# Causal mask for the self-attention scores: split between TensorE mask matmuls and ScalarE writes into the score banks

A Trainium2 kernel in raw Bass, reviewed for correctness before it was run.

## The reference

~~~python
import numpy as np
import jax
import jax.numpy as jnp
def _softmax(x, axis=-1):
    return jax.nn.softmax(x, axis=axis)
def _gelu(x):
    return jax.nn.gelu(x, approximate=True)
def _silu(x):
    return jax.nn.silu(x)
def _sigmoid(x):
    return jax.nn.sigmoid(x)
def _layernorm(x, axis=-1, eps=1e-05):
    m = jnp.mean(x, axis=axis, keepdims=True)
    v = jnp.var(x, axis=axis, keepdims=True)
    return (x - m) / jnp.sqrt(v + eps)
def _scatter_add(tgt, idx, src, axis=0):
    return tgt.at[idx].add(src)
def _segment_sum(src, seg, n):
    return jax.ops.segment_sum(src, seg, n)
kernel_name = 'mk_decoder_preln_d1_seqx_r8_e365d6'
def setup_inputs(seed: int=0):
    np.random.seed(seed)
    _w = jnp.asarray
    def _rec_inputs():
        import jax
        import jax.numpy as jnp
        _rk = jax.random.key(seed)
        x = -0.0005207 + 1.001 * jax.random.normal(jax.random.fold_in(_rk, 1), (8, 128, 512), jnp.float32)
        _lenS = 128 - jax.random.randint(jax.random.fold_in(_rk, 7), (8,), 0, max(1, 128 // 4) + 1, jnp.int32)
        _lenS2 = 128 - jax.random.randint(jax.random.fold_in(_rk, 8), (8,), 0, max(1, 128 // 4) + 1, jnp.int32)
        _ctx_4096P = jax.random.normal(jax.random.fold_in(_rk, 11), (8, 16, 512), jnp.float32)
        _ctx_4096c = jax.random.dirichlet(jax.random.fold_in(_rk, 511), 0.3 * jnp.ones((16,), jnp.float32), (8, 128))
        _ctx_4096t = jnp.einsum('bsk,bkd->bsd', _ctx_4096c, _ctx_4096P)
        _ctx_4096t = _ctx_4096t * jax.lax.rsqrt(jnp.mean(jnp.square(_ctx_4096t)) + 1e-12) * 0.953939
        ctx_4096 = -0.00010331 + 0.999899 * (_ctx_4096t + 0.3 * jax.random.normal(jax.random.fold_in(_rk, 611), (8, 128, 512), jnp.float32))
        return (x, ctx_4096)
    x, ctx_4096 = _rec_inputs()
    def _L0_attn_setup():
        import math
        import jax, jax.numpy as jnp
        import numpy as np
        B, T, E = (2, 256, 512)
        H, HKV = (32, 8)
        DH = E // H
        G = H // HKV
        ROPE_THETA = 500000.0
        ROPE_FACTOR = 32.0
        HI_FREQ_FACTOR = 4.0
        LO_FREQ_FACTOR = 1.0
        ORIG_CTX = 1024
        def _rope_cos_sin(t_len):
            inv_freq = 1.0 / ROPE_THETA ** (jnp.arange(0, DH, 2, dtype=jnp.float32) / DH)
            wavelen = 2.0 * math.pi / inv_freq
            cut_lo = ORIG_CTX / HI_FREQ_FACTOR
            cut_hi = ORIG_CTX / LO_FREQ_FACTOR
            inv_freq = jnp.where(wavelen > cut_hi, inv_freq / ROPE_FACTOR, inv_freq)
            smooth = (ORIG_CTX / wavelen - LO_FREQ_FACTOR) / (HI_FREQ_FACTOR - LO_FREQ_FACTOR)
            smoothed = (1.0 - smooth) * inv_freq / ROPE_FACTOR + smooth * inv_freq
            is_medium = ~(wavelen < cut_hi) & ~(wavelen > cut_lo)
            inv_freq = jnp.where(is_medium, smoothed, inv_freq)
            pos = jnp.arange(t_len, dtype=jnp.float32)
            freqs = pos[:, None] * inv_freq[None, :]
            emb = jnp.concatenate([freqs, freqs], axis=-1)
            return (jnp.cos(emb), jnp.sin(emb))
        def _rotate_half(x):
            x1, x2 = jnp.split(x, 2, axis=-1)
            return jnp.concatenate([-x2, x1], axis=-1)
        key = jax.random.key(seed)
        kx, kq, kk, kv, ko = jax.random.split(key, 5)
        w = lambda k, shape: jax.random.normal(k, shape, jnp.float32) * 0.02
        return {'x': jax.random.normal(kx, (B, T, E), jnp.float32), 'Wq': w(kq, (E, E)), 'Wk': w(kk, (HKV * DH, E)), 'Wv': w(kv, (HKV * DH, E)), 'Wo': w(ko, (E, E))}
    _L0_attn_all = _L0_attn_setup()
    _L0_attn_in = {k: v for k, v in _L0_attn_all.items() if k in ('Wq', 'Wk', 'Wv', 'Wo')}
    del _L0_attn_all
    def _L0_xattn_setup():
        import jax, jax.numpy as jnp
        import numpy as np
        import math
        HIDDEN = 512
        N_HEADS = 32
        HEAD_DIM = 128
        N_KV_HEADS = 4
        N_GROUPS = N_HEADS // N_KV_HEADS
        key = jax.random.key(seed)
        ks = jax.random.split(key, 6)
        B, NL, S = (8, 64, 512)
        latents = jax.random.normal(ks[0], (B, NL, HIDDEN), dtype=jnp.float32)
        context = jax.random.normal(ks[1], (B, S, HIDDEN), dtype=jnp.float32)
        scale = 1.0 / math.sqrt(HIDDEN)
        Wq = jax.random.normal(ks[2], (HIDDEN, N_HEADS * HEAD_DIM), dtype=jnp.float32) * scale
        Wk = jax.random.normal(ks[3], (HIDDEN, N_KV_HEADS * HEAD_DIM), dtype=jnp.float32) * scale
        Wv = jax.random.normal(ks[4], (HIDDEN, N_KV_HEADS * HEAD_DIM), dtype=jnp.float32) * scale
        Wo = jax.random.normal(ks[5], (N_HEADS * HEAD_DIM, HIDDEN), dtype=jnp.float32) * scale
        return {'latents': latents, 'context': context, 'Wq': Wq, 'Wk': Wk, 'Wv': Wv, 'Wo': Wo}
    _L0_xattn_all = _L0_xattn_setup()
    _L0_xattn_in = {k: v for k, v in _L0_xattn_all.items() if k in ('Wq', 'Wk', 'Wv', 'Wo')}
    del _L0_xattn_all
    def _L0_ffn_setup():
        import jax, jax.numpy as jnp
        import numpy as np
        HID, INT, LAT, NE, K = (512, 1024, 256, 8, 2)
        LN_EPS = 1e-05
        def _layernorm(x, gamma, beta):
            mu = jnp.mean(x, axis=-1, keepdims=True)
            var = jnp.var(x, axis=-1, keepdims=True)
            return (x - mu) * jax.lax.rsqrt(var + LN_EPS) * gamma + beta
        key = jax.random.key(seed)
        ks = jax.random.split(key, 8)
        s = lambda d: 1.0 / np.sqrt(d)
        return {'hidden_states': jax.random.normal(ks[0], (4, 256, HID), jnp.float32), 'gate_w': jax.random.normal(ks[1], (HID, NE), jnp.float32) * s(HID), 'up_w': jax.random.normal(ks[2], (HID, INT), jnp.float32) * s(HID), 'down_w': jax.random.normal(ks[3], (INT, HID), jnp.float32) * s(INT), 'fc1_w': jax.random.normal(ks[4], (HID, LAT), jnp.float32) * s(HID), 'fc2_w': jax.random.normal(ks[5], (LAT, HID), jnp.float32) * s(LAT), 'expert_w': jax.random.normal(ks[6], (LAT, LAT), jnp.float32), 'ln_gamma': jnp.ones((HID,), jnp.float32), 'ln_beta': jnp.zeros((HID,), jnp.float32)}
    _L0_ffn_all = _L0_ffn_setup()
    _L0_ffn_in = {k: v for k, v in _L0_ffn_all.items() if k in ('gate_w', 'up_w', 'down_w', 'fc1_w', 'fc2_w', 'expert_w', 'ln_gamma', 'ln_beta')}
    del _L0_ffn_all
    return {'x': x, 'ctx_4096': ctx_4096, 'L0_attn_Wq': _L0_attn_in['Wq'], 'L0_attn_Wk': _L0_attn_in['Wk'], 'L0_attn_Wv': _L0_attn_in['Wv'], 'L0_attn_Wo': _L0_attn_in['Wo'], 'L0_xattn_Wq': _L0_xattn_in['Wq'], 'L0_xattn_Wk': _L0_xattn_in['Wk'], 'L0_xattn_Wv': _L0_xattn_in['Wv'], 'L0_xattn_Wo': _L0_xattn_in['Wo'], 'L0_ffn_gate_w': _L0_ffn_in['gate_w'], 'L0_ffn_up_w': _L0_ffn_in['up_w'], 'L0_ffn_down_w': _L0_ffn_in['down_w'], 'L0_ffn_fc1_w': _L0_ffn_in['fc1_w'], 'L0_ffn_fc2_w': _L0_ffn_in['fc2_w'], 'L0_ffn_expert_w': _L0_ffn_in['expert_w'], 'L0_ffn_ln_gamma': _L0_ffn_in['ln_gamma'], 'L0_ffn_ln_beta': _L0_ffn_in['ln_beta']}
def reference(x, ctx_4096, L0_attn_Wq, L0_attn_Wk, L0_attn_Wv, L0_attn_Wo, L0_xattn_Wq, L0_xattn_Wk, L0_xattn_Wv, L0_xattn_Wo, L0_ffn_gate_w, L0_ffn_up_w, L0_ffn_down_w, L0_ffn_fc1_w, L0_ffn_fc2_w, L0_ffn_expert_w, L0_ffn_ln_gamma, L0_ffn_ln_beta):
    import jax
    import jax.numpy as jnp
    def _L0_attn_ref(x, Wq, Wk, Wv, Wo):
        import math
        import jax, jax.numpy as jnp
        import numpy as np
        B, T, E = (2, 256, 512)
        H, HKV = (32, 8)
        DH = E // H
        G = H // HKV
        ROPE_THETA = 500000.0
        ROPE_FACTOR = 32.0
        HI_FREQ_FACTOR = 4.0
        LO_FREQ_FACTOR = 1.0
        ORIG_CTX = 1024
        def _rope_cos_sin(t_len):
            inv_freq = 1.0 / ROPE_THETA ** (jnp.arange(0, DH, 2, dtype=jnp.float32) / DH)
            wavelen = 2.0 * math.pi / inv_freq
            cut_lo = ORIG_CTX / HI_FREQ_FACTOR
            cut_hi = ORIG_CTX / LO_FREQ_FACTOR
            inv_freq = jnp.where(wavelen > cut_hi, inv_freq / ROPE_FACTOR, inv_freq)
            smooth = (ORIG_CTX / wavelen - LO_FREQ_FACTOR) / (HI_FREQ_FACTOR - LO_FREQ_FACTOR)
            smoothed = (1.0 - smooth) * inv_freq / ROPE_FACTOR + smooth * inv_freq
            is_medium = ~(wavelen < cut_hi) & ~(wavelen > cut_lo)
            inv_freq = jnp.where(is_medium, smoothed, inv_freq)
            pos = jnp.arange(t_len, dtype=jnp.float32)
            freqs = pos[:, None] * inv_freq[None, :]
            emb = jnp.concatenate([freqs, freqs], axis=-1)
            return (jnp.cos(emb), jnp.sin(emb))
        def _rotate_half(x):
            x1, x2 = jnp.split(x, 2, axis=-1)
            return jnp.concatenate([-x2, x1], axis=-1)
        b, t, _ = x.shape
        q = (x @ Wq.T).reshape(b, t, H, DH).transpose(0, 2, 1, 3)
        k = (x @ Wk.T).reshape(b, t, HKV, DH).transpose(0, 2, 1, 3)
        v = (x @ Wv.T).reshape(b, t, HKV, DH).transpose(0, 2, 1, 3)
        cos, sin = _rope_cos_sin(t)
        cos = cos.astype(x.dtype)[None, None]
        sin = sin.astype(x.dtype)[None, None]
        q = q * cos + _rotate_half(q) * sin
        k = k * cos + _rotate_half(k) * sin
        qg = q.reshape(b, HKV, G, t, DH)
        scores = jnp.einsum('bhgtd,bhkd->bhgtk', qg.astype(jnp.float32), k.astype(jnp.float32)) / math.sqrt(DH)
        causal = jnp.tril(jnp.ones((t, t), dtype=bool))
        scores = jnp.where(causal[None, None, None], scores, jnp.finfo(jnp.float32).min)
        attn = jax.nn.softmax(scores, axis=-1).astype(x.dtype)
        ctx = jnp.einsum('bhgtk,bhkd->bhgtd', attn, v)
        out = ctx.reshape(b, H, t, DH).transpose(0, 2, 1, 3).reshape(b, t, E)
        return out @ Wo.T
    def _L0_xattn_ref(latents, context, Wq, Wk, Wv, Wo):
        import jax, jax.numpy as jnp
        import numpy as np
        import math
        HIDDEN = 512
        N_HEADS = 32
        HEAD_DIM = 128
        N_KV_HEADS = 4
        N_GROUPS = N_HEADS // N_KV_HEADS
        b, q_len, _ = latents.shape
        kv_len = q_len + context.shape[1]
        hidden_states = jnp.concatenate([context, latents], axis=1)
        q = (latents @ Wq).reshape(b, q_len, N_KV_HEADS, N_GROUPS, HEAD_DIM)
        k = (hidden_states @ Wk).reshape(b, kv_len, N_KV_HEADS, HEAD_DIM)
        v = (hidden_states @ Wv).reshape(b, kv_len, N_KV_HEADS, HEAD_DIM)
        scale = 1.0 / math.sqrt(HEAD_DIM)
        scores = jnp.einsum('bqhgd,bkhd->bhgqk', q, k) * scale
        attn = jax.nn.softmax(scores.astype(jnp.float32), axis=-1).astype(q.dtype)
        out = jnp.einsum('bhgqk,bkhd->bqhgd', attn, v)
        out = out.reshape(b, q_len, N_HEADS * HEAD_DIM)
        return out @ Wo
    def _L0_ffn_ref(hidden_states, gate_w, up_w, down_w, fc1_w, fc2_w, expert_w, ln_gamma, ln_beta):
        import jax, jax.numpy as jnp
        import numpy as np
        HID, INT, LAT, NE, K = (512, 1024, 256, 8, 2)
        LN_EPS = 1e-05
        def _layernorm(x, gamma, beta):
            mu = jnp.mean(x, axis=-1, keepdims=True)
            var = jnp.var(x, axis=-1, keepdims=True)
            return (x - mu) * jax.lax.rsqrt(var + LN_EPS) * gamma + beta
        logits = jnp.einsum('bsh,he->bse', hidden_states, gate_w)
        routing_weights, selected_experts = jax.lax.top_k(logits, K)
        h = jax.nn.relu(jnp.einsum('bsh,hi->bsi', hidden_states, up_w)) ** 2
        shared_out = jnp.einsum('bsi,ih->bsh', h, down_w)
        x_latent = jnp.einsum('bsh,hl->bsl', hidden_states, fc1_w)
        expert_out = jnp.einsum('bsl,lm->bsm', x_latent, expert_w)
        moe_out = expert_out * jnp.sum(routing_weights, axis=-1, keepdims=True)
        routed_out = jnp.einsum('bsl,lh->bsh', moe_out, fc2_w)
        return _layernorm(shared_out + routed_out, ln_gamma, ln_beta)
    x = x + _L0_attn_ref(_layernorm(x, axis=-1), L0_attn_Wq, L0_attn_Wk, L0_attn_Wv, L0_attn_Wo)
    x = x + _L0_xattn_ref(_layernorm(x, axis=-1), ctx_4096, L0_xattn_Wq, L0_xattn_Wk, L0_xattn_Wv, L0_xattn_Wo)
    x = x + _L0_ffn_ref(_layernorm(x, axis=-1), L0_ffn_gate_w, L0_ffn_up_w, L0_ffn_down_w, L0_ffn_fc1_w, L0_ffn_fc2_w, L0_ffn_expert_w, L0_ffn_ln_gamma, L0_ffn_ln_beta)
    return x
_drawn_inputs = setup_inputs
def setup_inputs(seed=0):
    import zlib
    import numpy as np
    out = dict(_drawn_inputs(seed))
    spreads = {'L0_ffn_ln_gamma': (1.0, 0.2), 'L0_ffn_ln_beta': (0.0, 0.1)}
    factors = {'L0_attn_Wq': 6.91, 'L0_attn_Wk': 5.791}
    for name, (base, spread) in spreads.items():
        noise = np.random.default_rng([zlib.crc32(name.encode()), seed]).standard_normal(out[name].shape)
        drawn = base * np.exp(spread * noise) if base else spread * noise
        out[name] = jnp.asarray(drawn.astype(out[name].dtype))
    for name, factor in factors.items():
        out[name] = (out[name] * factor).astype(out[name].dtype)
    return out
~~~

## The kernel before

This version passed the check below.

Parts that the change does not touch are left out, as marked.

~~~python
from contextlib import ExitStack
import numpy as np
import concourse.bass as bass
from concourse import mybir
F32 = mybir.dt.float32
F32R = mybir.dt.float32r
ALU = mybir.AluOpType
ACT = mybir.ActivationFunctionType
AX = mybir.AxisListType
P = 128
NB = 8
D = 512
KC = D // P
EPS = 1e-5
SH, SKV, SD = 32, 8, 16
SG = SH // SKV
S_SCALE = 1.0 / float(np.sqrt(SD))
MASKED = -float(2.0 ** 126)
XH, XKV, XD = 32, 4, 128
XG = XH // XKV
KEYS = 2 * P
X_SCALE = 1.0 / float(np.sqrt(XD))
DUOS = NB * XG // 2
PB = XG // 2
INT, LAT, NE = 1024, 256, 8
IC, LC = INT // P, LAT // P
KB = 1024
def decoder_layer(nc, x, ctx, s_wq, s_wk, s_wv, s_wo, x_wq, x_wk, x_wv, x_wo, gate_w, up_w, down_w,
                  fc1_w, fc2_w, expert_w, gamma, beta, rope, out):
    with ExitStack() as stack:
        def sem(name):
            return stack.enter_context(nc.semaphore(name))
# ... lines 33 to 38 left out
        def sb(name, region, kb, shape, dt=F32):
            return nc.alloc_sbuf_tensor_at(name, [P, *shape], dt, offset=at[region] + int(kb * KB))
        def f32(ap):
            return ap.bitcast(F32)
        x_res = sb("x_res", "X", 0, [NB, D])
        ident = sb("ident", "C", 0, [P])
        ident_r = sb("ident_r", "C", 0.5, [P], F32R)
        rope_t = sb("rope_t", "C", 1, [4 * SD])
        stats = sb("stats", "C", 1.25, [6])
# ... lines 48 to 50 left out
        var_eps = sb("var_eps", "C", 1.5, [1])
        bd_mask = sb("bd_mask", "C", 1.53125, [SG])
        bd_half = sb("bd_half", "C", 1.9375, [2, SG])
        top8 = sb("top8", "C", 1.5625, [2, NE])
        route = sb("route", "C", 1.6875, [2])
# ... lines 56 to 62 left out
        SQl = sb("SQl", "WO", 8, [KC, D], F32R)
        SOh = sb("SOh", "WO", 16, [SG, D], F32R)
        SOl = sb("SOl", "WO", 24, [SG, D], F32R)
        XKh = sb("XKh", "Q", 0, [KC, D], F32R)
        XKl = sb("XKl", "Q", 8, [KC, D], F32R)
# ... lines 68 to 73 left out
        SLOTS = 4
# ... lines 75 to 81 left out
        PS = 4
# ... lines 83 to 88 left out
        kr = sb("kr", "ST", 4, [D])
        mask_r = sb("mask_r", "ST", 6.5, [P], F32R)
        a_nb = sb("a_nb", "ST", 7.125, [SH])
        a_sum = sb("a_sum", "ST", 7.25, [SH])
        a_rec = sb("a_rec", "ST", 7.375, [SH])
        mask_f = sb("mask_f", "ST", 7.5, [P])
        VBW = P + SD
        Vbdh = sb("Vbdh", "F", 0, [SKV * VBW], F32R)
# ... lines 97 to 117 left out
        KV = sb("KV", "KV", 0, [3, 1024], F32R)
# ... lines 119 to 143 left out
        X3h = sb("X3h", "KV", 0, [KC, KEYS], F32R)
        X3l = sb("X3l", "KV", 4, [KC, KEYS], F32R)
        gam = sb("gam", "WO", 0, [D])
        bet = sb("bet", "WO", 2, [D])
        yr = sb("yr", "WO", 12, [2, D])
        yy = sb("yy", "WO", 16, [2, D])
        yo = sb("yo", "WO", 20, [2, D])
        xb = sb("xb", "WO", 24, [2, D])
        lgT = sb("lgT", "WO", 28, [KEYS])
        logits = sb("logits", "WO", 29.25, [2, NE])
        hr = sb("hr", "O", 0, [2, D])
        hq = sb("hq", "O", 4, [2, D])
        LTh = sb("LTh", "O", 8, [LC, KEYS], F32R)
        LTl = sb("LTl", "O", 10, [LC, KEYS], F32R)
        ETh = sb("ETh", "O", 12, [LC, KEYS], F32R)
        ETl = sb("ETl", "O", 14, [LC, KEYS], F32R)
        kv_scratch = nc.dram_tensor("kv_scratch", (XKV, NB, P, 1024), F32, kind="Internal").ap()
        bank = [stack.enter_context(nc.psum_tensor(f"bank{i}", [P, 512], F32)) for i in range(8)]
        def split3(pe, dst, lh, ll, rh, rl, start, stop):
            pe.matmul(dst, lh, rh, start=start, stop=False)
            pe.matmul(dst, lh, rl, start=False, stop=False)
            return pe.matmul(dst, ll, rh, start=False, stop=stop)
        ld_x0, ld_x, ld_q, ld_kv, ld_o, ld_xk, ld_xv, ld_rope = (sem(n) for n in (
            "ld_x0", "ld_x", "ld_q", "ld_kv", "ld_o", "ld_xk", "ld_xv", "ld_rope"))
        ld_cx = [sem(f"ld_cx{i}") for i in range(4)]
        st_u = [sem(f"st_u{i}") for i in range(SLOTS)]
        g_const, g_rstd1, g_rstd, g_kbd, g_norm, g_xk, g_xv = (sem(n) for n in (
            "g_const", "g_rstd1", "g_rstd", "g_kbd", "g_norm", "g_xk", "g_xv"))
        pe_w, pe_xn, pe_ct, pe_ht, pe_qkv, pe_u, pe_qk, pe_s, pe_pt, pe_pv, pe_wo = (sem(n) for n in (
            "pe_w", "pe_xn", "pe_ct", "pe_ht", "pe_qkv", "pe_u", "pe_qk", "pe_s", "pe_pt", "pe_pv", "pe_wo"))
        a_w, a_xn, a_ct, a_ht, a_v, a_u, a_qk, a_exp, a_pt, a_o = (sem(n) for n in (
            "a_w", "a_xn", "a_ct", "a_ht", "a_v", "a_u", "a_qk", "a_exp", "a_pt", "a_o"))
        a_wog, a_xk, a_xv = sem("a_wog"), sem("a_xk"), sem("a_xv")
        v_ptl_half, v_ol_half = sem("v_ptl_half"), sem("v_ol_half")
        v_c, v_w, v_st, v_xn, v_xnl, v_ctl, v_htl, v_rt, v_qr, v_vl, v_ul, v_qkl, v_kbd, v_nb, \
            v_rec, v_ptl, v_ol, v_x2, v_st2, v_xn2 = (sem(n) for n in (
                "v_c", "v_w", "v_st", "v_xn", "v_xnl", "v_ctl", "v_htl", "v_rt", "v_qr", "v_vl", "v_ul",
                "v_qkl", "v_kbd", "v_nb", "v_rec", "v_ptl", "v_ol", "v_x2", "v_st2", "v_xn2"))
        b_ld_first = sem("b_ld_first")
        b_ld = [sem(f"b_ld{i}") for i in range(4)]
        b_kv = [sem(f"b_kv{i}") for i in range(3)]
        b_pe_q, b_pe_s, b_pe_pt, b_pe_pv, b_pe_wo = (sem(n) for n in (
            "b_pe_q", "b_pe_s", "b_pe_pt", "b_pe_pv", "b_pe_wo"))
        b_a_w, b_a_q, b_a_exp, b_a_pt, b_a_o = (sem(n) for n in (
            "b_a_w", "b_a_q", "b_a_exp", "b_a_pt", "b_a_o"))
        b_v_mx, b_v_nb, b_v_rec, b_v_pt, b_v_q, b_v_o, b_v_x = (sem(n) for n in (
            "b_v_mx", "b_v_nb", "b_v_rec", "b_v_pt", "b_v_q", "b_v_o", "b_v_x"))
        b_g_w, b_g_norm = sem("b_g_w"), sem("b_g_norm")
        ld_gate, c_ld, c_out = sem("ld_gate"), sem("c_ld"), [sem("c_out0"), sem("c_out1")]
        c_pe_x, c_pe_g, c_pe_gt, c_pe_h, c_pe_l, c_pe_e, c_pe_y = (sem(n) for n in (
            "c_pe_x", "c_pe_g", "c_pe_gt", "c_pe_h", "c_pe_l", "c_pe_e", "c_pe_y"))
        c_a_x, c_a_g, c_a_hr, c_a_h, c_a_l = (sem(n) for n in (
            "c_a_x", "c_a_g", "c_a_hr", "c_a_h", "c_a_l"))
        c_v_g0, c_v_st, c_v_xn, c_v_x, c_v_h2, c_v_h, c_v_l, c_v_r, c_v_y, c_v_n = (
            sem(n) for n in ("c_v_g0", "c_v_st", "c_v_xn", "c_v_x", "c_v_h2", "c_v_h", "c_v_l",
                             "c_v_r", "c_v_y", "c_v_n"))
        c_g_r, c_g_xb = sem("c_g_r"), sem("c_g_xb")
        W0 = XG
        WPG = 2 * XG
        ffn_chunks = (
            [(up_w[kc * P:(kc + 1) * P, n * D:(n + 1) * D], UPh[:, kc, n * D:(n + 1) * D],
              UPl[:, kc, n * D:(n + 1) * D]) for kc in range(KC) for n in range(INT // D)]
            + [(fc1_w[c * 2 * P:(c + 1) * 2 * P, :].rearrange("(k p) n -> p k n", p=P),
                F1h[:, 2 * c:2 * c + 2, :], F1l[:, 2 * c:2 * c + 2, :]) for c in range(KC // 2)]
            + [(fc2_w[c * P:(c + 1) * P, :], F2h[:, c, :], F2l[:, c, :]) for c in range(LC)]
            + [(expert_w.rearrange("(k p) n -> p k n", p=P), EXh[:, :, :], EXl[:, :, :])]
            + [(down_w[c * P:(c + 1) * P, :], DNh[:, c, :], DNl[:, c, :]) for c in range(IC)])
        NUP = KC * INT // D
        NFC = KC // 2 + LC
        NF = len(ffn_chunks)
        def wq_src(g, h):
            return x_wq.rearrange("(k p) (h n) -> h p k n", p=P, n=XD)[XG * g + h]
        def wo_src(g, h):
            return x_wo.rearrange("(h p) n -> h p n", p=XD)[XG * g + h]
        def chunk_steps(last):
            steps = [((0, 0, 1, 2, 3, 4, 5, 5)[h], "wo", h) for h in range(XG)]
            if not last:
                steps += [(17 + h, "wq", h) for h in range(XG)]
            else:
                steps += [(17 + i, "ffn", i) for i in range(NUP)]
                steps += [(22 + i - NUP, "ffn", i) for i in range(NUP, NUP + NFC)]
                steps += [(min(26 + i - NUP - NFC, DUOS), "ffn", i) for i in range(NUP + NFC, NF)]
            return sorted(steps, key=lambda step: step[0])
        def raw_view(slot, dst):
            v = raw[:, slot, :]
            if len(dst.shape) == 3:
                v = v.rearrange("p (k n) -> p k n", k=dst.shape[1])
            return v
        def targets(kind, i):
            if kind == "wo":
                return WOh[:, i, :], WOl[:, i, :]
            if kind == "wq":
                return WQh[:, i, :, :], WQl[:, i, :, :]
            return ffn_chunks[i][1:]
        WBANK = (2, 3, 4, 5, 6, 7, 5, 0, 5, 0)
        CBANK = (2, 3, 4, 5, 1, 0, 6, 1)
        QBANK = (2, 3, 5, 4)
        LN3_STEPS = (14, 16)
        U_START = [("k", 0, g, 0, 6 + g % 2) for g in range(XKV)] + [("v", 0, None, 0, 7)]
        U_BATCH = [u for b in range(NB) for u in (
            ("v", b + 1, None, 0, 1) if b < NB - 1 else ("v", 0, None, 1, 1),
            ("k", 1, b, 0, 7) if b < XKV else ("k", 0, b - XKV, 1, 7))]
        U_LAST = [("v", b, None, 1, (b + 1) % 2) for b in range(1, NB - 1)]
        U_END = [("v", NB - 1, None, 1, 1)] + [("k", 1, g, 1, 7 - g % 2) for g in range(XKV)]
        UNITS = U_START + U_BATCH[:-1] + U_LAST + U_BATCH[-1:] + U_END
        NU = len(UNITS)
        U_B0, U_E0 = len(U_START), len(UNITS) - len(U_END)
        U_L0 = U_B0 + len(U_BATCH) - 1
        LAST_STEPS = {2: U_L0, 4: U_L0 + 1, 5: U_L0 + 2, 6: U_L0 + 3, 7: U_L0 + 4}
        def stored_in(slot, count):
            return 32 * ((count - slot + SLOTS - 1) // SLOTS)
        def ctx_units(b):
            return 1 + max(n for n, (kind, i, _, part, _) in enumerate(UNITS)
                           if part == 0 and i == (b if kind == "v" else b // 4))
        block = stack.enter_context(nc.Block())
        @block.sync
        def _(sp):
            sp.dma_start(x_res[:, 0, :], x[0]).then_inc(ld_x0, 16)
            sp.dma_start(rope_t[:], rope).then_inc(ld_rope, 16)
            sp.dma_start(rawQ[:], s_wq.rearrange("(m p) n -> p m n", p=P)).then_inc(ld_q, 16)
            sp.dma_start(rawKV[:, 0, :], s_wk).then_inc(ld_kv, 16)
            sp.dma_start(rawKV[:, 1, :], s_wv).then_inc(ld_kv, 16)
            for b in range(4):
                sp.dma_start(cx[:, b, :], ctx[b]).then_inc(ld_cx[b], 16)
            sp.dma_start(rawXK[:], x_wk.rearrange("(k p) n -> p k n", p=P)).then_inc(ld_xk, 16)
            sp.dma_start(rawO[:], s_wo.rearrange("(m p) n -> p m n", p=P)).then_inc(ld_o, 16)
            sp.dma_start(rawXV[:], x_wv.rearrange("(k p) n -> p k n", p=P)).then_inc(ld_xv, 16)
            sp.dma_start(x_res[:, 1:, :], x[1:].rearrange("b t d -> t b d")).then_inc(ld_x, 16)
            for b in range(4, NB):
                sp.wait_ge(pe_ct, b - 3)
                sp.dma_start(cx[:, b - 4, :], ctx[b]).then_inc(ld_cx[b - 4], 16)
            def store_unit(n):
                kind, i, g, part, _ = UNITS[n]
                slot = n % SLOTS
                sp.wait_ge(v_ul, n + 1)
                for hl in range(2):
                    src = f32(KVst[:, slot, hl, :])
                    if kind == "k":
                        at_k = hl * KEYS + part * P
                        sp.dma_start(kv_scratch[g, 4 * i:4 * i + 4, :, at_k:at_k + P].rearrange("b p n -> p b n"),
                                     src.rearrange("p (b n) -> p b n", n=P)).then_inc(st_u[slot], 16)
                    else:
                        at_v = (2 + hl) * KEYS + part * P
# ... lines 287 to 319 left out
            def group(g, last):
# ... lines 321 to 324 left out
                for k in range(DUOS):
                    for n, (step, kind, i) in enumerate(w_loads):
                        if step == k and n >= 4:
                            sp.wait_ge(b_g_w, W0 + WPG * g + n - 3)
                            dst = targets(kind, i)[0]
                            src = (wo_src(g, i) if kind == "wo" else wq_src(g + 1, i) if kind == "wq"
                                   else ffn_chunks[i][0])
                            sp.dma_start(raw_view(n % 4, dst), src).then_inc(b_ld[n % 4], 16)
                    if k == 26 and not last:
                        first_loads(g + 1)
                    for done, gg, b in kv_loads:
# ... lines 336 to 353 left out
        def _(gp):
            gp.memset(ident[:], 0.0).then_inc(g_const, 1)
            gp.memset(mask_f[:], 0.0).then_inc(g_const, 1)
            gp.memset(bd_half[:], 1.0).then_inc(g_const, 1)
            gp.memset(half[:], -0.5).then_inc(g_const, 1)
            gp.wait_ge(g_const, 4)
            gp.affine_select(out=ident[:], in_=ident[:], compare_op=ALU.not_equal, fill=1.0, base=0,
                             pattern=[[-1, P]], channel_multiplier=1).then_inc(g_const, 1)
            gp.affine_select(out=mask_f[:], in_=mask_f[:], compare_op=ALU.is_ge, fill=MASKED, base=0,
                             pattern=[[-1, P]], channel_multiplier=1).then_inc(g_const, 1)
            def inv_std1(b):
# ... lines 365 to 368 left out
            gp.affine_select(out=bd_half[:], in_=bd_half[:], compare_op=ALU.is_ge, fill=0.0, base=0,
                             pattern=[[-64, 2], [-SD, SG]], channel_multiplier=1).then_inc(g_const, 1)
            gp.wait_ge(g_const, 7)
            gp.affine_select(out=bd_half[:], in_=bd_half[:], compare_op=ALU.is_ge, fill=0.0, base=SD - 1,
                             pattern=[[64, 2], [SD, SG]], channel_multiplier=-1).then_inc(g_const, 1)
            gp.wait_ge(g_const, 8)
            gp.tensor_tensor(bd_mask[:], bd_half[:, 0, :], bd_half[:, 1, :], ALU.add).then_inc(g_const, 1)
            def diagonal_keys(b, ms):
                for m in ms:
                    gp.wait_ge(a_qk, 2 * b + 2)
                    src = f32(KTh[:, m, :]).unsqueeze(1).to_broadcast([P, SG, P])
                    gp.tensor_tensor(Kbdh[:, m, :].rearrange("p (c k) -> p c k", c=SG), src,
                                     bd_mask[:].unsqueeze(2).to_broadcast([P, SG, P]), ALU.mult).then_inc(g_kbd, 1)
            def lo_part(src, count, dst, hi):
                gp.wait_ge(b_a_w, count)
# ... lines 384 to 386 left out
            def normalise(b, j):
                gp.wait_ge(v_rec, SKV * b + j + 1)
                pj = Pa[:, j % PS, :].rearrange("p (c k) -> p c k", c=SG)
                gp.tensor_tensor(pj, pj, a_rec[:, SG * j:SG * j + SG].unsqueeze(2).to_broadcast([P, SG, P]),
                                 ALU.mult).then_inc(g_norm, 1)
            def batch(b, last):
                for j in range(2, SKV):
                    normalise(b, j)
                    if j == 3 and b + 2 < NB:
                        inv_std1(b + 2)
                if not last:
# ... lines 398 to 420 left out
            def norm(g, k):
                gp.wait_ge(b_v_rec, DUOS * g + k + 1)
                pk = Pb[:, k % 4, :, :]
                gp.tensor_tensor(pk, pk, b_rec[:, k % 4, :].unsqueeze(2).to_broadcast([P, 2, KEYS]),
                                 ALU.mult).then_inc(b_g_norm, 1)
            def inv_std(n):
# ... lines 427 to 432 left out
            def group(g, last):
                chunks = chunk_steps(last)
                def split_weights(k):
                    for n, (step, kind, i) in enumerate(chunks):
                        if step == k:
                            hi, lo = targets(kind, i)
                            lo_part(raw_view(n % 4, lo), W0 + WPG * g + n + 1, lo, hi)
                for k in range(DUOS):
                    if k + 2 < DUOS:
                        norm(g, k + 2)
                    elif not last:
                        norm(g + 1, k + 2 - DUOS)
                    if last and k - 1 in LN3_STEPS:
                        inv_std(LN3_STEPS.index(k - 1) + 1)
                    split_weights(k)
# ... lines 448 to 457 left out
            with gp.Fori(0, NB // 2 - 1) as c:
                pair(c, False)
            pair(NB // 2 - 1, True)
        @block.tensor
        def _(pe):
# ... lines 463 to 494 left out
                op.then_inc(pe_qk, 1)
                for m in range(KC):
                    op = pe.transpose(bank[4][:, m * P:(m + 1) * P], kr[:, m * P:(m + 1) * P], ident[:])
                op.then_inc(pe_qk, 1)
            def turn_context(b):
                pe.wait_ge(ld_cx[b % 4], 16 * (b // 4) + 16)
                for kc in range(KC):
                    op = pe.transpose(bank[CBANK[b]][:, kc * P:(kc + 1) * P], cx[:, b % 4, kc * P:(kc + 1) * P], ident[:])
                op.then_inc(pe_ct, 1)
            def turn_latents(b):
                pe.wait_ge(v_xn2, b + 1)
                for kc in range(KC):
                    op = pe.transpose(bank[0][:, kc * P:(kc + 1) * P], xn2[:, kc * P:(kc + 1) * P], ident[:])
                op.then_inc(pe_ht, 1)
            def unit(n):
                kind, i, g, _, bk = UNITS[n]
                before = [m for m in range(n) if UNITS[m][4] == bk]
                if before:
                    pe.wait_ge(v_ul, before[-1] + 1)
                for kc in range(KC):
                    if kind == "k":
                        cols = slice(4 * i * P, (4 * i + 4) * P)
                        op = split3(pe, bank[bk][:], XKh[:, kc, g * XD:(g + 1) * XD], XKl[:, kc, g * XD:(g + 1) * XD],
                                    XTh[:, kc, cols], XTl[:, kc, cols], kc == 0, kc == KC - 1)
                    else:
                        cols = slice(i * P, (i + 1) * P)
                        op = split3(pe, bank[bk][:], XTh[:, kc, cols], XTl[:, kc, cols],
                                    XVh[:, kc, :], XVl[:, kc, :], kc == 0, kc == KC - 1)
                op.then_inc(pe_u, 1)
            def scores(b, m):
                halves = [(bank[2 + (2 * m + n) % 3], slice(64 * n, 64 * n + 64)) for n in range(2)]
                if m:
                    pe.wait_ge(a_exp, SKV * b + 2 * m - 1)
                for bk, _ in halves:
                    pe.matmul(bk[:].rearrange("p (c k) -> p c k", c=SG), ident_r[:],
                              mask_r[:].unsqueeze(1).to_broadcast([P, SG, P]), start=True, stop=False)
                pe.wait_ge(g_kbd, KC * b + m + 1)
                for bk, rows in halves:
                    pe.matmul(bk[:], QTh[rows, m, :], Kbdh[rows, m, :], start=False, stop=False)
                pe.wait_ge(v_qkl, 2 * b + 1)
                for bk, rows in halves:
                    pe.matmul(bk[:], QTl[rows, m, :], Kbdh[rows, m, :], start=False, stop=False)
                pe.wait_ge(v_kbd, KC * b + m + 1)
                for bk, rows in halves:
                    pe.matmul(bk[:], QTh[rows, m, :], Kbdl[rows, m, :], start=False, stop=True).then_inc(pe_s, 1)
            def queries(g_count, head, pair, bk):
                pe.wait_ge(b_g_w, g_count)
                for kc in range(KC):
                    op = split3(pe, bank[bk][:, (head % 2) * KEYS:(head % 2 + 1) * KEYS],
                                WQh[:, head, kc, :], WQl[:, head, kc, :],
                                XTh[:, kc, pair * KEYS:(pair + 1) * KEYS], XTl[:, kc, pair * KEYS:(pair + 1) * KEYS],
                                kc == 0, kc == KC - 1)
                op.then_inc(b_pe_q, 1)
            def first_queries(heads):
                for h in heads:
                    queries(h + 1, h, 0, QBANK[h // 2])
            def batch(b, last):
                def turn(j):
                    pe.wait_ge(g_norm, SKV * b + j + 1)
                    if j >= 2:
                        pe.wait_ge(v_ptl, SKV * b + j - 1)
                    elif j == 1 and b:
                        pe.wait_ge(v_x2, b)
                    for c in range(SG):
                        op = pe.transpose(bank[5 + j % 2][:, c * P:(c + 1) * P],
                                          Pa[:, j % PS, c * P:(c + 1) * P], ident[:])
                    op.then_inc(pe_pt, 1)
                def values(j):
                    if j == SKV - 1:
                        for n, split in enumerate((v_ptl_half, v_ptl)):
                            pe.wait_ge(split, SKV * b + SKV if n else b + 1)
                            cols = slice(n * KEYS, (n + 1) * KEYS)
                            op = split3(pe, bank[7][:, cols], Vbdh[:, j * P:(j + 1) * P], Vbdl[:, j * P:(j + 1) * P],
                                        PTah[:, j % 2, cols], PTal[:, j % 2, cols], False, n == 1)
                        op.then_inc(pe_pv, 1)
                        return
                    pe.wait_ge(v_ptl, SKV * b + j + 1)
                    if j == 0:
                        pe.wait_ge(v_vl, b + 1)
                        pe.wait_ge(v_ul, U_B0 + 2 * b)
                    op = split3(pe, bank[7][:], Vbdh[:, j * P:(j + 1) * P], Vbdl[:, j * P:(j + 1) * P],
                                PTah[:, j % 2, :], PTal[:, j % 2, :], j == 0, False)
                for j in range(SKV):
                    turn(j)
                    if j == 0:
# ... lines 580 to 589 left out
                        scores(b, 2)
                    if j == 2 and not last:
                        pe.wait_ge(v_xnl, b + 2)
                        pe.wait_ge(v_ul, U_B0 + 2 * b + 1)
                        q_product((0, 1))
                    if j == 3:
                        scores(b, 3)
                        if not last:
                            q_product((2, 3))
                    if j == 4 and not last:
                        kv_product(range(KC))
                    if j == 7 and not last:
                        turn_qk(b + 1)
                    if j in LAST_STEPS and last:
                        if j == 2:
                            pe.wait_ge(v_htl, b)
# ... lines 606 to 612 left out
                else:
                    unit(U_L0 + 5)
                for g in range(SG):
                    if g % 2 == 0:
                        pe.wait_ge(v_ol if g else v_ol_half, b + 1)
                    op = split3(pe, bank[6][:], OTh[:, g * P:(g + 1) * P], OTl[:, g * P:(g + 1) * P], SOh[:, g, :],
                                SOl[:, g, :], g == 0, g == SG - 1)
                op.then_inc(pe_wo, 1)
                if not last:
# ... lines 622 to 675 left out
            def scores_b(g, k):
# ... lines 677 to 682 left out
                for h in range(2):
                    head = 2 * i + h
                    op = split3(pe, bank[k % 3][:, h * KEYS:(h + 1) * KEYS],
                                Qh[:, (b // 2) % 2, head, (b % 2) * P:(b % 2 + 1) * P],
                                Ql[:, (b // 2) % 2, head, (b % 2) * P:(b % 2 + 1) * P],
                                KV[:, slot, 0:KEYS], KV[:, slot, KEYS:2 * KEYS], True, True)
                op.then_inc(b_pe_s, 1)
            def out_piece(g, b, i):
# ... lines 691 to 730 left out
            def group(g, last):
                for k in range(DUOS):
                    if k + 2 < DUOS or not last:
                        if k + 2 < DUOS:
                            if k:
# ... lines 736 to 749 left out
                    if k >= PB:
                        out_piece(g, k // PB - 1, k % PB)
                    if k < DUOS - XG or not last:
                        if k % 2 == 0:
                            pe.wait_ge(b_v_q, 4 + 16 * g + k // 2)
                        if g == 0 and k == 0:
                            pe.wait_ge(v_ul, NU)
                        if k < DUOS - XG:
# ... lines 758 to 772 left out
            def pair(c, last):
# ... lines 774 to 820 left out
                for t in range(2):
                    for m in range(IC):
                        if t == 0 and m % 2 == 0:
                            pe.wait_ge(c_v_h, 4 * c + m // 2 + 1)
                        op = split3(pe, bank[6 + t][:], HBh[:, m, t * P:(t + 1) * P], HBl[:, m, t * P:(t + 1) * P],
                                    DNh[:, m, :], DNl[:, m, :], m == 0, m == IC - 1)
                    op.then_inc(c_pe_y, 1)
            with pe.Fori(0, NB // 2 - 1) as c:
                pair(c, False)
            pair(NB // 2 - 1, True)
        @block.scalar
        def _(act):
            def hi(dst, src):
                return act.activation(dst, src, ACT.Copy)
            def weight_a(n):
                act.wait_ge(pe_w, n + 1)
# ... lines 837 to 844 left out
                act.wait_ge(pe_xn, b + 1)
                hi(xnTh[:], bank[0][:].rearrange("p (k n) -> p k n", k=KC)).then_inc(a_xn, 1)
            def values_hi(b):
                act.wait_ge(pe_qkv, 2 * b + 2)
                hi(Vbdh[:].rearrange("p (j c) -> p j c", c=VBW)[:, :, 0:SD],
                   bank[0][:, P:2 * P].rearrange("p (j d) -> p j d", j=SKV)).then_inc(a_v, 1)
            def qk_hi(b):
                act.wait_ge(pe_qk, 2 * b + 1)
                hi(QTh[:], bank[1][:].rearrange("p (k n) -> p k n", k=KC)).then_inc(a_qk, 1)
                act.wait_ge(pe_qk, 2 * b + 2)
                hi(KTh[:], bank[4][:].rearrange("p (k n) -> p k n", k=KC)).then_inc(a_qk, 1)
            def context_hi(b):
                act.wait_ge(pe_ct, b + 1)
                hi(XTh[:, :, b * P:(b + 1) * P],
                   bank[CBANK[b]][:].rearrange("p (k n) -> p k n", k=KC)).then_inc(a_ct, 1)
            def latents_hi(b):
                act.wait_ge(pe_ht, b + 1)
                act.wait_ge(pe_u, ctx_units(b))
                hi(XTh[:, :, b * P:(b + 1) * P], bank[0][:].rearrange("p (k n) -> p k n", k=KC)).then_inc(a_ht, 1)
            def unit_hi(n):
                act.wait_ge(pe_u, n + 1)
                if n >= SLOTS:
                    act.wait_ge(st_u[n % SLOTS], 32 * (n // SLOTS))
                hi(KVst[:, n % SLOTS, 0, :], bank[UNITS[n][4]][:]).then_inc(a_u, 1)
            def probs(b, j):
                act.wait_ge(v_nb, SKV * b + j + 1)
                if SKV * b + j >= PS:
                    act.wait_ge(pe_pt, SKV * b + j - PS + 1)
                for c in range(SG):
                    h = SG * j + c
                    op = act.activation(Pa[:, j % PS, c * P:(c + 1) * P], bank[2 + j % 3][:, c * P:(c + 1) * P],
                                        ACT.Exp, bias=a_nb[:, h:h + 1], scale=1.0, accum_out=a_sum[:, h:h + 1])
                op.then_inc(a_exp, 1)
            def first_wq(h):
                act.wait_ge(b_ld_first, 16 * XG)
                act.wait_ge(pe_s, SKV * NB)
                hi(WQh[:, h, :, :], raw_first[:, h, :].rearrange("p (k n) -> p k n", k=KC)).then_inc(b_a_w, 1)
            def batch(b, last):
                for j in range(SKV):
                    act.wait_ge(pe_pt, SKV * b + j + 1)
                    hi(PTah[:, j % 2, :], bank[5 + j % 2][:]).then_inc(a_pt, 1)
                    if j + 3 < SKV:
                        probs(b, j + 3)
                    if j == 0:
                        unit_hi(U_B0 + 2 * b)
                        if not last:
                            xn_hi(b + 1)
                    if j in LAST_STEPS and last:
                        unit_hi(LAST_STEPS[j])
                if not last:
                    qk_hi(b + 1)
                act.wait_ge(pe_pv, b + 1)
                hi(OTh, bank[7][:]).then_inc(a_o, 1)
                if not last:
                    values_hi(b + 1)
                    for j in range(3):
                        probs(b + 1, j)
                else:
                    for h in range(4):
                        first_wq(h)
                    unit_hi(U_L0 + 5)
                unit_hi(U_E0 - 1 if last else U_B0 + 2 * b + 1)
                latents_hi(b)
            for n in range(4):
                weight_a(n)
            xn_hi(0)
            for n in range(4, 6):
# ... lines 912 to 919 left out
            for m in range(KC):
                act.activation(rawOg[:, m, :].rearrange("p (g j d) -> p g j d", g=SG, j=SKV),
                               rawO[:, m, :].rearrange("p (j g d) -> p g j d", j=SKV, g=SG),
                               ACT.Copy).then_inc(a_wog, 1)
            unit_hi(0)
            qk_hi(0)
# ... lines 926 to 948 left out
            def probs_b(g, k):
# ... lines 950 to 954 left out
                op.then_inc(b_a_exp, 1)
            def queries(count, fill, parity, bk=6):
                act.wait_ge(b_pe_q, 2 * count)
                hi(Qh[:, parity, 2 * fill:2 * fill + 2, :],
                   bank[bk][:].rearrange("p (h n) -> p h n", h=2)).then_inc(b_a_q, 1)
            for n in range(4):
                first_wq(4 + n)
# ... lines 962 to 974 left out
            def outputs(g, k):
                act.wait_ge(b_pe_pv, DUOS * g + k + 1)
                if g == 0 and k == 0:
                    for slot in range(SLOTS):
                        act.wait_ge(st_u[slot], stored_in(slot, NU))
# ... lines 980 to 982 left out
            def group(g, last):
                chunks = chunk_steps(last)
                def split_weights(k):
                    for n, (step, kind, i) in enumerate(chunks):
                        if step == k:
                            if kind == "wo":
                                act.wait_ge(b_pe_wo, PB * NB * g + 1)
                            elif kind == "wq" or i < NUP:
                                act.wait_ge(b_pe_q, XG + DUOS * g + 17 + i)
                            elif i < NUP + NFC:
# ... lines 993 to 998 left out
                for k in range(DUOS):
# ... lines 1000 to 1003 left out
                    elif not last:
                        probs_b(g + 1, k + 2 - DUOS)
                    if k % 2 == 1 and (k < DUOS - XG or not last):
                        queries(4 + 16 * g + k // 2 + 1, (k % XG) // 2, (k // XG + 1) % 2)
                    split_weights(k)
# ... lines 1009 to 1035 left out
            with act.Fori(0, NB // 2 - 1) as c:
                pair(c, False)
            pair(NB // 2 - 1, True)
        @block.vector
        def _(dve):
            def lo(dst, src, hi_part):
                return dve.tensor_tensor(dst, src, f32(hi_part), ALU.subtract)
            dve.memset(f32(Vbdh[:]), 0.0).then_inc(v_c, 1)
            dve.memset(f32(Vbdl[:]), 0.0).then_inc(v_c, 1)
            dve.wait_ge(g_const, 6)
            dve.tensor_copy(ident_r[:], ident[:]).then_inc(v_c, 1)
            dve.tensor_copy(mask_r[:], mask_f[:]).then_inc(v_c, 1)
            def ln1_stats(b):
                dve.drain()
# ... lines 1050 to 1071 left out
            HD = SD // 2
# ... lines 1073 to 1114 left out
            def diagonal_keys(b, ms):
                dve.wait_ge(v_qkl, 2 * b + 2)
                for m in ms:
                    dve.tensor_tensor(Kbdl[:, m, :].rearrange("p (c k) -> p c k", c=SG),
                                      f32(KTl[:, m, :]).unsqueeze(1).to_broadcast([P, SG, P]),
                                      bd_mask[:].unsqueeze(2).to_broadcast([P, SG, P]), ALU.mult).then_inc(v_kbd, 1)
            def context_lo(b):
                dve.wait_ge(a_ct, b + 1)
# ... lines 1123 to 1133 left out
            def maxima(b, j):
                dve.wait_ge(pe_s, SKV * b + j + 1)
                hs = slice(SG * j, SG * j + SG)
                dve.tensor_reduce(a_nb[:, hs], bank[2 + j % 3][:].rearrange("p (c k) -> p c k", c=SG), AX.X,
                                  ALU.max, negate=True).then_inc(v_nb, 1)
            def reciprocals_a(b, j):
                dve.wait_ge(a_exp, SKV * b + j + 1)
# ... lines 1141 to 1253 left out
            def reciprocals(g, k):
                dve.wait_ge(b_a_exp, DUOS * g + k + 1)
                dve.reciprocal(b_rec[:, k % 4, :], b_sum[:, k % 4, :]).then_inc(b_v_rec, 1)
            def queries(count, fill, parity, bk=6):
                dve.wait_ge(b_a_q, count)
                lo(Ql[:, parity, 2 * fill:2 * fill + 2, :], bank[bk][:].rearrange("p (h n) -> p h n", h=2),
# ... lines 1260 to 1389 left out
_INS = ["x", "ctx_4096", "L0_attn_Wq", "L0_attn_Wk", "L0_attn_Wv", "L0_attn_Wo", "L0_xattn_Wq", "L0_xattn_Wk",
        "L0_xattn_Wv", "L0_xattn_Wo", "L0_ffn_gate_w", "L0_ffn_up_w", "L0_ffn_down_w", "L0_ffn_fc1_w",
        "L0_ffn_fc2_w", "L0_ffn_expert_w", "L0_ffn_ln_gamma", "L0_ffn_ln_beta"]
def kernel(**inputs):
# ... lines 1394 to 1399 left out
    for name in _INS:
        a = _np.ascontiguousarray(inputs[name])
        arrays[f"in_{name}_dram"] = a
        args.append(nc.dram_tensor(f"in_{name}_dram", a.shape, _mybir.dt.from_np(a.dtype), kind="ExternalInput").ap())
    table = rope_tables()
    arrays["rope_dram"] = table
    args.append(nc.dram_tensor("rope_dram", table.shape, _mybir.dt.from_np(table.dtype), kind="ExternalInput").ap())
    args.append(nc.dram_tensor("out_0_dram", (NB, P, D), F32, kind="ExternalOutput").ap())
# ... lines 1408 to 1411 left out
~~~

## The change

The self-attention scores used to begin with an identity-times-mask matmul into each score bank, which cost TensorE a full 512-column pass per group of heads. The new version lets ScalarE put the mask into the bank, straight after the exponentials that empty it, and the score matmuls then accumulate onto it with `start=False`. TensorE keeps the mask matmul where the bank last held something other than scores: the first use of each bank, and every j = 2, since bank 4 also takes the key transposes. A new semaphore, `a_mask`, tells TensorE when the mask is in place.

~~~diff
--- before.py
+++ after.py
@@ -173,8 +173,9 @@
             "pe_w", "pe_xn", "pe_ct", "pe_ht", "pe_qkv", "pe_u", "pe_qk", "pe_s", "pe_pt", "pe_pv", "pe_wo"))
         a_w, a_xn, a_ct, a_ht, a_v, a_u, a_qk, a_exp, a_pt, a_o = (sem(n) for n in (
             "a_w", "a_xn", "a_ct", "a_ht", "a_v", "a_u", "a_qk", "a_exp", "a_pt", "a_o"))
         a_wog, a_xk, a_xv = sem("a_wog"), sem("a_xk"), sem("a_xv")
+        a_mask = sem("a_mask")
         v_ptl_half, v_ol_half = sem("v_ptl_half"), sem("v_ol_half")
         v_c, v_w, v_st, v_xn, v_xnl, v_ctl, v_htl, v_rt, v_qr, v_vl, v_ul, v_qkl, v_kbd, v_nb, \
             v_rec, v_ptl, v_ol, v_x2, v_st2, v_xn2 = (sem(n) for n in (
                 "v_c", "v_w", "v_st", "v_xn", "v_xnl", "v_ctl", "v_htl", "v_rt", "v_qr", "v_vl", "v_ul",
@@ -249,8 +250,12 @@
         NU = len(UNITS)
         U_B0, U_E0 = len(U_START), len(UNITS) - len(U_END)
         U_L0 = U_B0 + len(U_BATCH) - 1
         LAST_STEPS = {2: U_L0, 4: U_L0 + 1, 5: U_L0 + 2, 6: U_L0 + 3, 7: U_L0 + 4}
+        def mask_by_pe(b, j):
+            return j == 2 or (b == 0 and j < 2)
+        def masks_by_act(b, j):
+            return sum(not mask_by_pe(bb, jj) for bb in range(NB) for jj in range(SKV) if (bb, jj) <= (b, j))
         def stored_in(slot, count):
             return 32 * ((count - slot + SLOTS - 1) // SLOTS)
         def ctx_units(b):
             return 1 + max(n for n, (kind, i, _, part, _) in enumerate(UNITS)
@@ -524,11 +529,14 @@
             def scores(b, m):
                 halves = [(bank[2 + (2 * m + n) % 3], slice(64 * n, 64 * n + 64)) for n in range(2)]
                 if m:
                     pe.wait_ge(a_exp, SKV * b + 2 * m - 1)
-                for bk, _ in halves:
-                    pe.matmul(bk[:].rearrange("p (c k) -> p c k", c=SG), ident_r[:],
-                              mask_r[:].unsqueeze(1).to_broadcast([P, SG, P]), start=True, stop=False)
+                for n, (bk, _) in enumerate(halves):
+                    if mask_by_pe(b, 2 * m + n):
+                        pe.matmul(bk[:].rearrange("p (c k) -> p c k", c=SG), ident_r[:],
+                                  mask_r[:].unsqueeze(1).to_broadcast([P, SG, P]), start=True, stop=False)
+                if masks_by_act(b, 2 * m + 1):
+                    pe.wait_ge(a_mask, masks_by_act(b, 2 * m + 1))
                 pe.wait_ge(g_kbd, KC * b + m + 1)
                 for bk, rows in halves:
                     pe.matmul(bk[:], QTh[rows, m, :], Kbdh[rows, m, :], start=False, stop=False)
                 pe.wait_ge(v_qkl, 2 * b + 1)
@@ -874,8 +882,12 @@
                     h = SG * j + c
                     op = act.activation(Pa[:, j % PS, c * P:(c + 1) * P], bank[2 + j % 3][:, c * P:(c + 1) * P],
                                         ACT.Exp, bias=a_nb[:, h:h + 1], scale=1.0, accum_out=a_sum[:, h:h + 1])
                 op.then_inc(a_exp, 1)
+                nb, nj = (b, j + 3) if j + 3 < SKV else (b + 1, j - 6)
+                if nj >= 0 and nb < NB and not mask_by_pe(nb, nj):
+                    act.activation(bank[2 + j % 3][:].rearrange("p (c k) -> p c k", c=SG),
+                                   mask_f[:].unsqueeze(1).to_broadcast([P, SG, P]), ACT.Copy).then_inc(a_mask, 1)
             def first_wq(h):
                 act.wait_ge(b_ld_first, 16 * XG)
                 act.wait_ge(pe_s, SKV * NB)
                 hi(WQh[:, h, :, :], raw_first[:, h, :].rearrange("p (k n) -> p k n", k=KC)).then_inc(b_a_w, 1)
~~~

## The check

The check is the build for the chip, then a run in the instruction-level simulator with its race detector on. The run must end, and the outputs must be finite and agree with the reference within bounds. The ways it can end:

A. it passes
B. a data race: two accesses to the same memory (SBUF, PSUM or DRAM) that nothing orders, a PSUM bank conflict among them
C. a semaphore race: a wait that different increments can meet, or an increment or clear that is not ordered with a wait and can change what the wait sees
D. deadlock or hang: instructions wait on each other for ever, whether the build finds the cycle, the simulator stops, or the run times out
E. NaN or inf turns up in an output or on the way
F. wrong values: finite, but they differ from the reference by more than the check allows
G. a read of memory that was never written or still holds another tile's data, or an access out of bounds
H. the build refuses the kernel: no space, an operand or instruction that the hardware rules do not allow, or a check of the builder such as low-precision accumulation
I. the chip stops the program with an error

## The review, before the run

**Accumulating onto ScalarE data (most risk).** The Trainium skill's PSUM page says that ScalarE writes leave the written-bits alone, and that a matmul without the first flag adds only where the bit is set. So the bits of banks 2, 3 and 4 must be set over all 512 columns and all quadrants whenever `mask_by_pe` is false.
- Scores use bank `2 + j % 3`: bank 2 for j = 0, 3, 6; bank 3 for j = 1, 4, 7; bank 4 for j = 2, 5.
- In batch 0, j = 0, 1, 2 still run the full-bank `start=True` mask matmul, which sets every bit.
- The visible users of banks 2 and 3 during the batches are scores only. Units use 0, 1, 6, 7; `turn` uses 5 and 6; values use 7; Wo uses 6; latents use 0. The omitted products appear to use 1 and 0, judging by the `v_ul` wait and `values_hi`.
- Bank 4 also takes `pe.transpose(bank[4]...)` of `kr`. Each j = 2 follows it with a fresh `start=True`, and j = 5 builds on that.
- `stop=True` does not clear bits. `first_queries` reuses these banks only after the last scores.

**Which bank gets which mask.** `probs(b, j)` masks for j+3 in the same batch, or for j-6 in the next.
- j = 0..4 give 3..7. j = 5 gives -1 and is skipped, leaving bank 4 to the transposes.
- j = 6 gives (b+1, 0) in bank 2, and j = 7 gives (b+1, 1) in bank 3. In each case it is the bank just read.
- In batch 7, `nb < NB` stops the writes for j = 6 and 7.

**Counts.** ScalarE increments `a_mask` in the order (0,3)…(0,7), (1,0), (1,1), (1,3)…, which is the order `masks_by_act` counts. Batch 0 has 5 and each later batch 7, so 54 in all, and the last wait is 54. `scores(0,0)` skips its wait at 0; `scores(0,1)` waits for 1. Only ScalarE increments, so no wait can be met by another source.

**Deadlock.** Each mask write follows its exponentials with no wait between.
- For m = 1, 2, 3 the masks needed come after exp(b,0), exp(b,2) and exp(b,4), exactly the exponentials that `a_exp` already demands.
- For m = 0 the mask follows exp(b-1,7). `turn(7)` has already waited for that through `g_norm`, and it precedes `turn_qk`. No new cycle.

**Ordering on the banks.**
- DVE's maximum reads the bank before ScalarE writes it: `act.wait_ge(v_nb, ...)`.
- TensorE's earlier matmuls finished before that maximum, through `pe_s`.
- TensorE's next accumulation waits for `a_mask`.
- The mask write follows the exponentials' reads on ScalarE with no semaphore. This is a write after a read on one in-order engine, normally safe. A very strict detector could object.

**`mask_f` now lives longer.** It was only copied once into `mask_r`.
- It occupies ST 7.5 to 8.0 KiB, directly after `a_rec`. No visible tensor overlaps it in this phase.
- Its last reader is the write after exp(7,4), before `pe_s` reaches 64, which `first_wq` waits for.
- Hidden allocations are the remaining doubt.
- The GpSimd writes reach ScalarE through `dve.wait_ge(g_const, 6)`, DVE program order and `v_nb`.

**Shapes and operands.** Output `[128,4,128]` and the zero-step broadcast of `mask_f` match. ScalarE may write fp32 to PSUM. One more semaphore leaves the total under the 256 on the core, of which some are reserved.

**Numerics.** The mask is 0 or -2^126, copied exactly in fp32. The additions start from the same value that the identity matmul gave. Masked scores stay finite.

**Least trust:** accumulation with `start=False` onto the ScalarE seed, which rests in part on nothing else touching the bits of banks 2 and 3 between batches. After it come the unseen neighbours of `mask_f`.

Chances: A 82%, B 6%, C 1%, D 2%, E 1%, F 5%, G 1%, H 2%, I 0%.
Forecast: A.

## The result

The version failed with a data race.

~~~text
RaceCondition: Single-core race (core 0)
WRITE(bank2) without proper synchronization with prior op READ(bank2) which is Activation instruction #29, but this WRITE is only synchronized with Activation instructions through #26.
Prior Instruction I-9471 : ACT Activation wait:S[v_nb]>=1 out=[dt.float32@Pa_87_set:[[2048, 128], [1, 128]], dt.float32@a_sum_96_set:[[32, 128], [1, 1]]] in=[dt.float32@bank2_set:[[512, 128], [1, 128]], dt.float32@a_nb_95_set:[[32, 128], [1, 1]], 1, 0] func=ActivationFunctionType.Exp 
Current Instruction I-9475 : ACT Activation out=[dt.float32@bank2_set:[[512, 128], [1, 512]]] in=[dt.float32@mask_f_98_set:[[128, 128], [0, 4], [1, 128]], 0, 1, 0] func=ActivationFunctionType.Copy  update:S[a_mask]++1
~~~

## Why

**The fault** is the new tail of `probs`, in the ScalarE block. Four Exp activations, one for each `c`, read 128 columns each of `bank[2 + j % 3]`. Only the last of them signals: `op.then_inc(a_exp, 1)`. With no wait in between, the same engine then overwrites all 512 columns of that bank: `act.activation(bank[2 + j % 3][:].rearrange("p (c k) -> p c k", c=SG), mask_f[:]..., ACT.Copy)`.

**Placing the message.** The earlier instruction carries `wait:S[v_nb]>=1`. The wait in `probs` is `SKV * b + j + 1`, so b = 0 and j = 0, and the bank is `bank[2 + 0]`, which is bank2.
- For (0, 0) the next user of the bank is (0, 3). `mask_by_pe(0, 3)` is false, so the mask is written here. It is the first mask write that ScalarE issues.
- The two names, I-9471 and I-9475, are four apart. That fits the Exp of c = 0 followed by those of c = 1, 2 and 3, and then the Copy.
- The shapes agree: the read covers `[1, 128]` of the bank, the write `[1, 512]`.

**Why the checker objects.** It does not take program order on ScalarE as proof that an earlier read has finished. It credits the Copy only with what waits have shown.
- The last visible wait before the Copy is the one on `v_nb`. It stands in front of the Exps, so it can carry knowledge only of older ScalarE work. That knowledge passes through `maxima`, which raises `v_nb`.
- The message puts that knowledge at #26, while the read is #29.
- `a_exp` would show that the Exps have finished, but ScalarE does not wait on it before the Copy.

**Why the earlier version passed here.** The bank was next written by TensorE, behind `pe.wait_ge(a_exp, SKV * b + 2 * m - 1)`. Moving the mask write from TensorE to ScalarE took it out from behind that wait. The new `a_mask` wait orders only what comes after the Copy.

**Repair.** None is shown. The smallest that the evidence supports is one line inside the new `if`, before the Copy (not run): `act.wait_ge(a_exp, SKV * b + j + 1)`.
- `a_exp` rises once per call of `probs`, and the calls run in order of b and j, so this value is exactly the increment of the Exps just issued.
- The wait is for the engine's own earlier instruction, so it closes no cycle.
- One increment on the fourth Exp should cover the first three. In the version that passed, TensorE overwrote these banks after a wait on that same increment.
- It is a real ordering and does not merely quiet the checker. Its price is that ScalarE waits out the end of its pipeline before each of the 54 mask writes.

The counts in `masks_by_act`, the placement in `mask_by_pe` and the wait on `a_mask` in `scores` have no part in this race.

**Not settled.** The report gives one race, at the first mask write. Whether a later pair would also be reported is not shown. Nor is it shown that accumulation with `start=False` onto the ScalarE data gives right values, or that `mask_f` stays intact until the last batch.

## On a chip

Nothing shown settles whether this does harm on a chip. The Trainium skill's PSUM and TensorE pages call ScalarE's queue strict FIFO, and the Copy starts at column 0, which the oldest of the four Exps read, so harm looks unlikely. But the skill's ScalarE page says that back-to-back activations overlap, and no page measures a write after a read on that engine.

## The review in hindsight

The review found the very pair and let it go: "This is a write after a read on one in-order engine, normally safe. A very strict detector could object." It judged that program order on ScalarE would most likely count as ordering for the race detector, and left B at 6%. No line of code closed that suspicion.

The deadlock paragraph had stated the same fact as a merit: "Each mask write follows its exponentials with no wait between."

The printed code gave a hint. The kernel orders accesses within one engine explicitly: `gp.wait_ge(g_const, 4)` before GpSimd rewrites `ident`, which it had itself filled, and `gp.wait_ge(g_const, 7)` between two selects on `bd_half`. Those cases are on GpSimd and include reads after writes, so they are no proof for ScalarE. They should still have prompted the question of which wait orders the Copy after the Exps. The old code answered it with `a_exp` on TensorE, and the new write has nothing in its place.

The bank rotation, the 54 increments and the ordering against TensorE and VectorE were worked out with care, and the report contradicts none of them.

## What to carry to other kernels

When a change moves a write from one engine to another, list the waits that guarded the old write and find the replacement for each at the new place. Here the race detector did not accept program order on ScalarE as ordering a write after a read, so where an engine overwrites what it has just read, look for a wait or an explicit drain between the two that shows the read has finished, such as a wait on the engine's own completion semaphore. A wait placed before the read shows nothing about the end of that read.
